# A change to a kernel

A Trainium2 kernel in raw Bass. Each change is traced through the code before it is run; then its result is given, and at the end why.

## The inputs

From the reference program:

~~~python
kernel_name = 'mk_decoder_postln_d1_seqx_r4_ef8fb2'
~~~

The reference program's inputs, by name, type and shape:

~~~text
x: float32 [16, 256, 256]
ctx_1024: float32 [16, 77, 256]
L0_attn_in_w: float32 [512, 256]
L0_attn_in_b: float32 [512]
L0_attn_conv_w: float32 [512, 1, 4]
L0_attn_conv_b: float32 [512]
L0_attn_xp_w: float32 [32, 512]
L0_attn_xp_b: float32 [32]
L0_attn_out_w: float32 [256, 16]
L0_attn_out_b: float32 [256]
L0_xattn_gamma_media: float32 [256]
L0_xattn_beta_media: float32 [256]
L0_xattn_gamma_lat: float32 [256]
L0_xattn_beta_lat: float32 [256]
L0_xattn_Wq: float32 [256, 1024]
L0_xattn_bq: float32 [1024]
L0_xattn_Wkv: float32 [256, 2048]
L0_xattn_bkv: float32 [2048]
L0_xattn_Wo: float32 [1024, 256]
L0_xattn_bo: float32 [256]
L0_ffn_expert_embeddings: float32 [8, 256]
L0_ffn_first_linear: float32 [8, 512, 256]
L0_ffn_second_linear: float32 [8, 256, 512]
~~~

## The kernel

This version passes the check below. Parts that the changes do not touch are left out, as marked.

~~~python
from contextlib import ExitStack
import numpy as np
import concourse.bass as bass
from concourse import mybir
F32 = mybir.dt.float32
F32R = mybir.dt.float32r
U32 = mybir.dt.uint32
ALU = mybir.AluOpType
ACT = mybir.ActivationFunctionType
AX = mybir.AxisListType
P = 128
B, S, D = 16, 256, 256
CTX = 77
H, DH = 8, 128
INNER = H * DH
DI, NST, TAPS = 512, 16, 4
E, I = 8, 512
NTOK = B * S
CAP = NTOK // E
EPS = 1e-5
KD = D // P
NT = S // P
NC = DI // P
KEYS = S + CTX
KCOL = KEYS + KEYS % 2
KT = 3
KROWS = [P, P, CTX]
ROW = D + 4
ST = CAP // P
QSCALE = float(DH) ** -0.5
S0, T0, AVB, WOB, G0, NG = 0, 2, 3, 4, 5, 3
V_INB, V_CW, V_CB, V_BQ, V_BK, V_BV = 0, 4, 20, 24, 32, 40
V_GM, V_BM, V_GL, V_BL, V_N = 48, 50, 52, 54, 56
UNITS = [
    [("k", 1, "att"), ("in", 0, "nxt"), ("q", 1, "att")],
    [("k", 2, "att"), ("v", 2, "att"), ("in", 1, "nxt")],
    [("k", 3, "att"), ("v", 3, "att"), ("q", 2, "att")],
    [("k", 4, "att"), ("v", 4, "att"), ("ctxT", 0, "nxt")],
    [("k", 5, "att"), ("q", 3, "att"), ("xp", 0, "nxt"), ("x2T", 0, "prv")],
    [("k", 6, "att"), ("v", 5, "att"), ("op", 0, "nxt"), ("dots", 0, "prv")],
    [("k", 7, "att"), ("ln", 0, "nxt")],
    [("k", 0, "nxt"), ("cum", 0, "prv"), ("q", 0, "nxt"), ("v", 0, "nxt"), ("v", 1, "nxt")],
]
TURN_AT = [1, 2, 1, 2, 1, 2, 2, 2]
FLAT = [u for slot in UNITS for u in slot]
assert len(FLAT) % NG == 0
def need(eng, sem, value):
    if isinstance(value, int) and value <= 0:
        return
    eng.wait_ge(sem, value)
def at(b, value):
    return isinstance(b, int) and b == value
def build(nc, x, xT, ctxt, in_w, xp_w, out_w, vecs, vec16, Wq, Wkv, Wo, bo, emb, W1, W2, out):
    slots = nc.dram_tensor("slots", (E * CAP + 4 * P, ROW), F32).ap()
    accd = nc.dram_tensor("accd", (NTOK + CAP, D), F32).ap()
    top = ExitStack()
    with top:
        def sb(name, shape, dt=F32, where=top):
            return where.enter_context(nc.sbuf_tensor(name, shape, dt))
        def sem(name):
            return top.enter_context(nc.semaphore(name))
        ps = top.enter_context(nc.psum_tensor("ps", [P, 8, 512], F32))
        ident = sb("ident", [P, P])
        powm = sb("powm", [P, 4])
        raw = sb("raw", [P, 2, 1024])
        MIXER = (("hp", [P, NC, S + TAPS - 1]),
                 ("cv", [P, NC, S]),
                 ("th", [P, NC, S]),
                 ("inw", [P, KD, DI]), ("xts", [P, KD, S]), ("xs", [P, NT, D]))
        mixer = ExitStack()
        hp, cv, th, inw, xts, xs = [sb(name, shape, F32, mixer) for name, shape in MIXER]
        mixer.close()
        w1_hi0 = sb("w1_hi0", [P, KD * I], F32R)
        w1_lo0 = sb("w1_lo0", [P, KD * I], F32R)
        w2_hi0 = sb("w2_hi0", [P, I // P * D], F32R)
        w2_lo0 = sb("w2_lo0", [P, I // P * D], F32R)
        xsl0 = sb("xsl0", [P, ST, ROW])
        assert sum(int(np.prod(shape[1:])) for _, shape in MIXER) <= 2 * KD * I + 2 * I // P * D + ST * ROW
        one = ExitStack()
        def s1(name, shape, dt=F32):
            return sb(name, shape, dt, one)
        w_hi = s1("w_hi", [P, 4, 2048], F32R)
        w_lo = s1("w_lo", [P, 4, 2048], F32R)
        xpr = s1("xpr", [P, NC, 2 * NST])
        xpw = s1("xpw", [P, NC, 80])
        oww = s1("oww", [NST + 1, D])
        vec = s1("vec", [P, V_N])
# ... lines 88 to 93 left out
        trash = s1("trash", [P, NT, 2])
        tokf = s1("tokf", [P, NT])
        cvec = s1("cvec", [P, D])
        initr = s1("initr", [P, ST, ROW])
# ... lines 98 to 141 left out
        c_rs = s1("c_rs", [P, NT])
        xrow = s1("xrow", [P, NT, ROW])
        x2T = s1("x2T", [P, KD, S])
        m8 = s1("m8", [P, NT, 8])
        i8 = s1("i8", [P, NT, 8], U32)
        idxf = s1("idxf", [P, NT, 2])
        mask = s1("mask", [P, NT, 2, E])
        dd = s1("dd", [P, NT])
        w2u = s1("w2u", [P, NT])
        den = s1("den", [P, NT])
        wgt = s1("wgt", [P, NT, 2])
        gate = s1("gate", [P, NT])
        tot = s1("tot", [P, NT, E])
        seen = s1("seen", [P, NT, E])
        prod = s1("prod", [P, NT * 2, E])
        rank = s1("rank", [P, NT, 2])
# ... lines 158 to 163 left out
        def s2(name, shape, dt=F32):
            return sb(name, shape, dt, two)
# ... lines 166 to 181 left out
        LR = 4
        LC = NTOK // (P * LR)
# ... lines 184 to 194 left out
        w_hi_set, w_lo_set, xpw_set = sem("w_hi_set"), sem("w_lo_set"), sem("xpw_set")
# ... lines 196 to 215 left out
        kvh_set, kvl_set = sem("kvh_set"), sem("kvl_set")
        xb_set, cst_set, cmv_set, cvv_set, crs_set, x2_set, x2_st = (
            sem("xb_set"), sem("cst_set"), sem("cmv_set"), sem("cvv_set"), sem("crs_set"), sem("x2_set"), sem("x2_st"))
        x2T_mm, x2T_set, dots_mm, m8_set, i8_set, idx_set, mask_set, dd_set, w2u_set, den_set, w1_set = (
            sem("x2T_mm"), sem("x2T_set"), sem("dots_mm"), sem("m8_set"), sem("i8_set"), sem("idx_set"),
            sem("mask_set"), sem("dd_set"), sem("w2u_set"), sem("den_set"), sem("w1_set"))
        route_step, tot_set, cum_mm, seen_set, prod_set, rank_set, slot_set, sc_done = (
            sem("route_step"), sem("tot_set"), sem("cum_mm"), sem("seen_set"), sem("prod_set"), sem("rank_set"),
            sem("slot_set"), sem("sc_done"))
        w1r_ld, w2r_ld, xsl_ld = sem("w1r_ld"), sem("w2r_ld"), [sem("xsl_ld0"), sem("xsl_ld1")]
# ... lines 226 to 230 left out
        fx_ld, fst_set, fmv_set, fvv_set, frs_set, fnm_set, fy_set, out_st = (
            [sem(f"fx_ld{i}") for i in range(LC)], sem("fst_set"), sem("fmv_set"), sem("fvv_set"), sem("frs_set"),
            sem("fnm_set"), sem("fy_set"), sem("out_st"))
        def need_apart(eng, sem, value):
            need(eng, sem, value)
            if not isinstance(value, int):
                eng.sem_inc(passed, 1)
        def freed(name, idx, b):
            return {
                "k": (kl_set, 8 * b + idx + 1), "q": (ql_set, 4 * b + idx + 1), "v": (vl_set, 6 * b + idx + 1),
                "in": (hp_set, 2 * b + idx + 1), "ctxT": (cxf_set, b + 1), "xp": (inp_set, b + 1),
                "op": (xa_set, b + 1), "ln": (lnf_set, 2 * b + 2), "x2T": (x2T_set, b + 1),
                "dots": (i8_set, 2 * b + 2), "cum": (prod_set, b + 1),
            }[name]
        def batch_of(who, b):
            return {"att": b, "nxt": b + 1, "prv": b - 1}[who]
        def units(slot, have):
            at = sum(len(u) for u in UNITS[:slot])
            return [(*u, at + n) for n, u in enumerate(UNITS[slot]) if u[2] in have]
        def before(place, b, have, had):
            for n in range(place - NG, -1, -NG):
                if FLAT[n][2] in have:
                    return freed(FLAT[n][0], FLAT[n][1], batch_of(FLAT[n][2], b))
            for n in range(len(FLAT) - NG + place % NG, -1, -NG):
                if FLAT[n][2] in had:
                    return freed(FLAT[n][0], FLAT[n][1], batch_of(FLAT[n][2], b - 1))
            return None
        def bank(place):
            return ps[:, G0 + place % NG, :]
        def bodies(eng, body):
            nxt, prv, att = {"nxt"}, {"prv"}, {"att"}
            body(-1, 1, nxt, set())
            body(0, 0, att | nxt, nxt)
            with eng.Fori(0, (B - 2) // 2) as i:
                for u in range(2):
                    body(2 * i + 1 + u, (1 + u) % 2, att | nxt | prv, att | nxt if u == 0 else att | nxt | prv)
            body(B - 1, (B - 1) % 2, att | prv, att | nxt | prv)
            body(B, B % 2, prv, att | prv)
        def ap(t):
            return t.bitcast(F32)
# ... lines 271 to 276 left out
        CHUNKS = [(wkv_v[k][:, 0:INNER], 1, k) for k in range(KD)]
# ... lines 278 to 281 left out
        SPLIT_AT = [[], [], [], [], [0, 1, 2], [3, 4], [5], [6, 7]]
        def staged(c):
            return staging[:, c, :] if c < 6 else raw[:, c - 6, :]
        def wpart(w, which, k, lo_col, n):
            return w[:, which, 1024 * k + lo_col:1024 * k + lo_col + n]
        block = top.enter_context(nc.Block())
        @block.sync
        def _(sp):
# ... lines 290 to 308 left out
            def body(b, par, have, had):
                if "nxt" in have and not at(b, -1):
                    a = b + 1
                    need(sp, in_mm, 2 * a)
# ... lines 313 to 317 left out
                if at(b, 0):
# ... lines 319 to 321 left out
                    sp.dma_start(w2r, W2[0]).then_inc(w2r_ld, 16)
                if "prv" in have:
                    c = b - 1
                    need(sp, x2_set, 2 * c + 2)
                    sp.dma_start(acc_rows[bass.ds(c, 1)].rearrange("o p t d -> (o p) t d"),
                                 xrow[:, :, 0:D]).then_inc(x2_st, 16)
            bodies(sp, body)
            sp.wait_ge(wl_set, 2)
            sp.dma_start(w1r, W1[1]).then_inc(w1r_ld, 16)
            sp.dma_start(w2r, W2[1]).then_inc(w2r_ld, 16)
            sp.wait_ge(seen_set, 2 * B)
            sp.wait_ge(rank_set, B)
            sp.wait_ge(x2_st, 16 * B)
# ... lines 335 to 360 left out
        def _(pe):
            def three(dst, hi1, lo1, hi2, lo2, first, last):
                pe.matmul(dst, hi1, lo2, start=first, stop=False, skip_group_check=True)
                pe.matmul(dst, lo1, hi2, start=False, stop=False, skip_group_check=True)
                return pe.matmul(dst, hi1, hi2, start=False, stop=last, skip_group_check=True)
            def scores(b, h):
                n = 8 * b + h
                need(pe, kl_set, n + 1)
                if h % 2 == 0:
                    need(pe, ql_set, 4 * b + h // 2 + 1)
                need(pe, exp_set, 2 * n)
                for t in range(NT):
                    c = (h % 2) * S + t * P
                    last = three(ps[:, S0 + t, 0:KCOL], q_hi[:, h // 2 % 2, c:c + P], q_lo[:, h // 2 % 2, c:c + P],
                                 k_hi[:, h % 2, :], k_lo[:, h % 2, :], True, True)
                last.then_inc(s_mm, 1)
# ... lines 377 to 390 left out
            def weighted(m, h, vdone):
                need(pe, pTl_set, 2 * m + 2)
                need(pe, vl_set, vdone)
                for j in range(KT):
                    r, c = KROWS[j], slice(h * DH, (h + 1) * DH)
                    last = three(ps[:, AVB, 0:S], v_hi[0:r, j, c], v_lo[0:r, j, c], pT_hi[0:r, j, :], pT_lo[0:r, j, :],
                                 j == 0, j == KT - 1)
                last.then_inc(av_mm, 1)
            def project(m, h):
                need(pe, oTl_set, m + 1)
                for t in range(NT):
                    c = slice(t * P, (t + 1) * P)
                    last = three(ps[:, WOB, t * D:(t + 1) * D], oT_hi[:, h % 2, c], oT_lo[:, h % 2, c],
                                 w_hi[:, 3, h * D:(h + 1) * D], w_lo[:, 3, h * D:(h + 1) * D],
                                 h == 0 and t == 0, h == H - 1)
                last.then_inc(wo_mm, 1)
            def unit(name, idx, bb, par, g):
# ... lines 408 to 487 left out
            def body(b, par, have, had):
                for h in range(H):
# ... lines 490 to 501 left out
                    for i, (name, idx, who, place) in enumerate(units(h, have) + [(None,) * 4]):
# ... lines 503 to 509 left out
                        if free := before(place, b, have, had):
                            need(pe, *free)
                        if at(b, -1) and name == "k":
                            pe.wait_ge(zero_set, 1)
                        if at(b, -1) and name in "kqv":
                            pe.wait_ge(w_lo_set, {"k": 2, "q": 4, "v": 6}[name])
                        unit(name, idx, batch_of(who, b), par if who == "att" else 1 - par, bank(place))
                    if at(b, -1) and h == 4:
                        pe.wait_ge(bvb_set, 1)
                        pe.wait_ge(small_ld, 64)
# ... lines 520 to 532 left out
            def rows(e, u, loaded):
                need(pe, xsl_ld[u], loaded)
                need(pe, xtl_set, 2 * e)
                for k in range(KD):
                    for s in range(ST):
                        last = pe.transpose(ps[:, k, s * P:(s + 1) * P], xsl[u][:, s, k * P:(k + 1) * P], ident[:])
                    last.then_inc(xt_mm, 1)
            def inner(e, u):
                need(pe, xtl_set, 2 * e + 2)
                need(pe, wl_set, 2 * e + 2)
                for i in range(I // P):
                    need(pe, hl_set, 4 * e - 3 + i)
                    for k in range(KD):
                        c = slice(k * I + i * P, k * I + (i + 1) * P)
                        last = three(ps[:, 2 + i, :], w1_hi[u][:, c], w1_lo[u][:, c], xs_hi[:, k, :], xs_lo[:, k, :],
                                     k == 0, k == KD - 1)
                    last.then_inc(h_mm, 1)
            def outer(e, u):
                for pair in range(ST // 2):
                    need(pe, yo_set, 4 * e - 2 + 2 * pair)
                    for i in range(I // P):
                        if pair == 0:
                            need(pe, hl_set, 4 * e + i + 1)
                        for half in range(2):
                            s = 2 * pair + half
                            c = slice(i * D, (i + 1) * D)
                            last = three(ps[:, 6 + pair, half * D:(half + 1) * D], h_hi[:, i, s * P:(s + 1) * P],
                                         h_lo[:, i, s * P:(s + 1) * P], w2_hi[u][:, c], w2_lo[u][:, c],
                                         i == 0 and half == 0, i == I // P - 1)
                    last.then_inc(o_mm, 1)
            rows(0, 0, 16)
# ... lines 564 to 576 left out
        def _(act):
            IDN = ACT.Identity
            def unit(name, idx, bb, par, g):
# ... lines 580 to 640 left out
                if name == "dots":
                    need(act, dd_set, bb + 1)
                    need(act, slot_set, bb)
                    act.activation(w2u[:], dd[:], ACT.Exp).then_inc(w2u_set, 1)
            def parts(e, u):
                need(act, w1r_ld, 16 * e + 16)
                need(act, h_mm, 4 * e - 4)
                act.activation(w1_hi[u][:], w1r, ACT.Copy).then_inc(wh_set, 1)
                need(act, w2r_ld, 16 * e + 16)
                need(act, o_mm, 2 * e - 2)
                act.activation(w2_hi[u][:], w2r, ACT.Copy).then_inc(wh_set, 1)
            def tanh_half(b, u):
                a = b + 1
                need(act, cv_set, 4 * a + 2 * u + 2)
                need(act, xp_mm, a)
                act.activation(th[:, 2 * u:2 * u + 2, :], cv[:, 2 * u:2 * u + 2, :], ACT.Tanh,
                               scale=0.5).then_inc(th_set, 1)
# ... lines 658 to 660 left out
            def body(b, par, have, had):
                for h in range(H):
                    n = 8 * b + h
                    here = "att" in have
                    prev = here if h else "prv" in have
                    prev2 = here if h > 1 else "prv" in have
                    if prev2:
                        need(act, av_mm, n - 1)
# ... lines 669 to 678 left out
                    for name, idx, who, place in todo[:here]:
                        unit(name, idx, batch_of(who, b), par if who == "att" else 1 - par, bank(place))
                    if prev:
                        need(act, av_mm, n - 1)
# ... lines 683 to 686 left out
                        act.activation(pT_hi[0:CTX, 2, :], ps[0:CTX, T0 + 1, 0:S], ACT.Copy).then_inc(pTh_set, 1)
                    if h == 2 and "nxt" in have:
                        tanh_half(b, 0)
                    for name, idx, who, place in todo[here:]:
                        unit(name, idx, batch_of(who, b), par if who == "att" else 1 - par, bank(place))
                    if h == 3 and "nxt" in have:
                        tanh_half(b, 1)
                    for c in SPLIT_AT[h] if at(b, -1) else ():
                        _, which, half = CHUNKS[c]
                        act.wait_ge(raw_ld[c], 16)
                        act.activation(w_hi[:, which, 1024 * half:1024 * (half + 1)], staged(c),
                                       ACT.Copy, scale=1.0 if which else QSCALE).then_inc(w_hi_set, 1)
                    if at(b, B - 1) and h == 0:
                        act.wait_ge(xp_mm, B)
                        parts(0, 0)
            bodies(act, body)
            def xparts(e):
                for k in range(KD):
                    need(act, xt_mm, 2 * e + k + 1)
                    need(act, h_mm, 4 * e)
                    act.activation(xs_hi[:, k, :], ps[:, k, :], ACT.Copy).then_inc(xth_set, 1)
            def relu(e):
                for i in range(I // P):
                    need(act, h_mm, 4 * e + i + 1)
                    need(act, o_mm, 2 * e)
                    act.activation(h_hi[:, i, :], ps[:, 2 + i, :], ACT.Relu).then_inc(hh_set, 1)
            def result(e, u):
                need(act, wsl_set, e + 1)
                need(act, add_done, 64 * (e - 1))
                for s in range(ST):
                    if s % 2 == 0:
                        need(act, o_mm, 2 * e + s // 2 + 1)
                    act.activation(yo[u][:, s, :], ps[:, 6 + s // 2, (s % 2) * D:(s % 2 + 1) * D], ACT.Copy,
                                   scale=wsl[u][:, s:s + 1]).then_inc(yo_set, 1)
# ... lines 721 to 740 left out
        def _(dve):
            def minus(dst, src, hi):
                return dve.tensor_tensor(dst, src, ap(hi), ALU.subtract)
            def unit(name, idx, bb, par, g):
# ... lines 745 to 764 left out
                if name == "xp":
                    need(dve, e1_set, bb + 1)
                    dve.tensor_scalar(ut[:], g[32:32 + NST, 0:S], 0.5, v16[:, 1:2], ALU.mult,
                                      ALU.add).then_inc(ut_set, 1)
                    need(dve, th2_set, bb + 1)
                    dve.scalar_tensor_tensor(out=gt[:], in0=th2[:], scalar=1.0, in1=ut[:], op0=ALU.add,
                                             op1=ALU.mult).then_inc(gt_set, 1)
                    need(dve, gt_set, bb + 1)
                    dve.scalar_tensor_tensor(out=inp[:], in0=gt[:], scalar=0.25, in1=g[64:64 + NST, 0:S],
                                             op0=ALU.mult, op1=ALU.mult).then_inc(inp_set, 1)
                    need(dve, dec_set, bb + 1)
                    need(dve, inp_set, bb + 1)
                    need(dve, op_mm, bb)
                    dve.tensor_tensor_scan(ys[0:NST, :], dec[:], inp[:], 0.0, ALU.mult, ALU.add).then_inc(ys_set, 1)
                if name == "op":
                    need(dve, op_mm, bb + 1)
# ... lines 781 to 786 left out
                    for t in range(NT):
                        need_apart(dve, ast_set, 2 * bb + t + 1)
                        dve.bn_aggr(a_mv[:, t, :], a_st[:, t, :]).then_inc(amv_set, 1)
                    need(dve, amv_set, 2 * bb + 2)
                    dve.tensor_scalar(a_vv[:, 0, :], a_mv[:, :, 1], 1.0, EPS, ALU.mult, ALU.add).then_inc(avv_set, 1)
                    dve.tensor_scalar(a_vv[:, 1, :], a_mv[:, :, 1], 1.0 + EPS, EPS * EPS, ALU.mult,
                                      ALU.add).then_inc(avv_set, 1)
                if name == "dots":
                    need(dve, slot_set, bb)
                    need_apart(dve, dots_mm, bb + 1)
                    for t in range(NT):
                        dve.max(m8[:, t, :], g[:, t * E:(t + 1) * E]).then_inc(m8_set, 1)
                    for t in range(NT):
                        need_apart(dve, m8_set, 2 * bb + t + 1)
                        dve.max_index(i8[:, t, :], m8[:, t, :], g[:, t * E:(t + 1) * E]).then_inc(i8_set, 1)
                    dve.tensor_tensor(dd[:], m8[:, :, 1], m8[:, :, 0], ALU.subtract).then_inc(dd_set, 1)
                    need(dve, i8_set, 2 * bb + 2)
                    dve.tensor_copy(idxf[:], i8[:, :, 0:2]).then_inc(idx_set, 1)
                    need(dve, idx_set, bb + 1)
                    dve.tensor_tensor(mask[:], iota8[:].unsqueeze(1).unsqueeze(1).broadcast_to([P, NT, 2, E]),
                                      idxf[:].unsqueeze(3).broadcast_to([P, NT, 2, E]),
                                      ALU.is_equal).then_inc(mask_set, 1)
                if name == "cum":
                    need(dve, cum_mm, bb + 1)
                    cum = g[:, 0:NT * E].rearrange("p (t e) -> p t e", e=E)
                    dve.tensor_tensor(prod[:].rearrange("p (t c) e -> p t c e", c=2),
                                      cum.unsqueeze(2).broadcast_to([P, NT, 2, E]), mask[:],
                                      ALU.mult).then_inc(prod_set, 1)
                    need(dve, prod_set, bb + 1)
                    dve.tensor_reduce(rank[:].rearrange("p t c -> p (t c)"), prod[:], AX.X,
                                      ALU.add).then_inc(rank_set, 1)
            def tap(a, ct, k):
                w = vec[:, V_CW + 4 * ct + k:V_CW + 4 * ct + k + 1]
                need(dve, tap_set[ct], 3 * a + k)
                op = dve.scalar_tensor_tensor(out=cv[:, ct, :], in0=hp[:, ct, k:k + S], scalar=w, in1=cv[:, ct, :],
                                              op0=ALU.mult, op1=ALU.add)
                if k < TAPS - 1:
                    op.then_inc(tap_set[ct], 1)
                else:
                    op.then_inc(cv_set, 1)
            def silu(a, u):
                need(dve, th_set, 2 * a + u + 1)
                o = (slice(None), slice(2 * u, 2 * u + 2), slice(None))
                dve.scalar_tensor_tensor(out=th[o], in0=th[o], scalar=1.0, in1=cv[o], op0=ALU.add,
                                         op1=ALU.mult).then_inc(h2_set, 1)
            dve.wait_ge(vec_ld, 16)
            dve.tensor_scalar(vec[:, V_BQ:V_BQ + H], vec[:, V_BQ:V_BQ + H], QSCALE, None, ALU.mult).then_inc(bq_set, 1)
            dve.wait_ge(xpr_ld, 16)
            dve.memset(xpw[:], 0.0).then_inc(xpw_set, 1)
# ... lines 836 to 848 left out
            def parts(e, u):
                need(dve, wh_set, 2 * e + 1)
                minus(w1_lo[u][:], w1r, w1_hi[u][:]).then_inc(wl_set, 1)
                need(dve, wh_set, 2 * e + 2)
                minus(w2_lo[u][:], w2r, w2_hi[u][:]).then_inc(wl_set, 1)
            def context_stats(b, par):
                need(dve, ctx_ld, 16 * b + 32)
                dve.bn_stats(x_st[:], cxs[:]).then_inc(xst_set, 1)
                need_apart(dve, xst_set, b + 2)
                dve.bn_aggr(x_mv[:], x_st[:]).then_inc(xmv_set, 1)
                need(dve, xmv_set, b + 2)
                dve.tensor_scalar(x_vv[:], x_mv[:, 1:2], EPS, None, ALU.add).then_inc(xvv_set, 1)
            def context_hi(b, par):
                need(dve, cxf_set, b + 2)
                need(dve, k_mm, 8 * b)
                dve.tensor_copy(kv_hi[1 - par][:, :, S:KEYS], full[:, :, S:KEYS]).then_inc(kvh_set, 1)
            def latents(b, par):
                need(dve, ars_set, b + 2)
                need(dve, ln_mm, b + 1)
                for t in range(NT):
                    dve.tensor_scalar(lnp[:, t, :], xa[:, t, :], a_mv[:, t, 0:1], a_rs[:, 1, t:t + 1],
                                      ALU.subtract, ALU.mult).then_inc(lnp_set, 1)
            def latents_hi(b, par):
                for k in range(KD):
                    need(dve, lnf_set, 2 * b + 3 + k)
                    dve.tensor_copy(kv_hi[1 - par][:, k, 0:S], full[:, k, 0:S]).then_inc(kvh_set, 1)
                need(dve, kvh_set, 3 * b + 6)
                minus(kv_lo[1 - par][:, 1, 0:S], full[:, 1, 0:S], kv_hi[1 - par][:, 1, 0:S]).then_inc(kvl_set, 1)
            def residual(b, par):
                need(dve, wo_mm, 8 * b)
                need(dve, x1_set, b)
                dve.tensor_tensor(xb[:].rearrange("p t d -> p (t d)"), ps[:, WOB, :],
                                  x1[1 - par][:].rearrange("p t d -> p (t d)"), ALU.add).then_inc(xb_set, 1)
            def residual_stats(b, par):
                need(dve, xb_set, b)
                for t in range(NT):
                    dve.bn_stats(c_st[:, t, :], xb[:, t, :]).then_inc(cst_set, 1)
                for t in range(NT):
                    need_apart(dve, cst_set, 2 * b - 1 + t)
                    dve.bn_aggr(c_mv[:, t, :], c_st[:, t, :]).then_inc(cmv_set, 1)
                need(dve, cmv_set, 2 * b)
                dve.tensor_scalar(c_vv[:], c_mv[:, :, 1], EPS, None, ALU.add).then_inc(cvv_set, 1)
            def first_weight(b, par):
                need(dve, w2u_set, b)
                dve.tensor_scalar(den[:], w2u[:], 1.0, None, ALU.add).then_inc(den_set, 1)
                need(dve, den_set, b)
                dve.reciprocal(wgt[:, :, 0], den[:]).then_inc(w1_set, 1)
            def t_(ct, k):
                return "nxt", lambda b, par: tap(b + 1, ct, k)
            STEPS_AT = {
                (0, "A"): [("nxt", context_stats)],
                (0, "D"): [t_(0, 1), t_(1, 1)],
                (1, "A"): [t_(0, 2)],
                (1, "B"): [t_(1, 2)],
                (1, "C"): [t_(0, 3)],
                (1, "D"): [t_(1, 3), ("prv", residual)],
                (2, "A"): [t_(2, 1)],
                (2, "B"): [t_(3, 1)],
                (2, "C"): [("prv", residual_stats), ("nxt", lambda b, par: silu(b + 1, 0))],
                (2, "D"): [t_(2, 2)],
                (3, "A"): [t_(3, 2)],
                (3, "B"): [t_(2, 3)],
                (3, "C"): [t_(3, 3)],
                (4, "A"): [("nxt", lambda b, par: silu(b + 1, 1))],
                (4, "C"): [("nxt", context_hi)],
                (6, "A"): [("prv", first_weight), ("nxt", latents)],
                (6, "D"): [("nxt", latents_hi)],
            }
            def steps(b, par, h, place, have):
                for who, step in STEPS_AT.get((h, place), ()):
                    if who in have:
                        step(b, par)
            def body(b, par, have, had):
                for h in range(H):
                    n = 8 * b + h
                    here = "att" in have
                    prev = here if h else "prv" in have
                    prev2 = here if h > 1 else "prv" in have
                    if here:
                        need(dve, s_mm, n + 1)
                        dve.tensor_reduce(nmx[:, h % 2, :], ps[:, S0:S0 + NT, 0:KEYS], AX.X, ALU.max,
                                          negate=True).then_inc(nmx_set, 1)
                    if prev2:
                        need(dve, oTh_set, n - 1)
                        minus(oT_lo[:, h % 2, :], ps[:, AVB, 0:S], oT_hi[:, h % 2, :]).then_inc(oTl_set, 1)
                    steps(b, par, h, "A", have)
                    if here:
                        need(dve, exp_set, 2 * n + 2)
                        dve.reciprocal(rinv[:, h % 2, :], rsum[:, h % 2, :]).then_inc(rinv_set, 1)
                    steps(b, par, h, "B", have)
                    todo = units(h, have)
                    for name, idx, who, place in todo[:here]:
                        unit(name, idx, batch_of(who, b), par if who == "att" else 1 - par, bank(place))
                    if prev:
                        need(dve, pTh_set, 2 * n - 1)
                        minus(pT_lo[:, 0:2, :].rearrange("p j s -> p (j s)"), ps[:, T0, :],
                              pT_hi[:, 0:2, :].rearrange("p j s -> p (j s)")).then_inc(pTl_set, 1)
                        need(dve, pTh_set, 2 * n)
                        minus(pT_lo[0:CTX, 2, :], ps[0:CTX, T0 + 1, 0:S], pT_hi[0:CTX, 2, :]).then_inc(pTl_set, 1)
                    steps(b, par, h, "C", have)
                    if at(b, B) and h == 3:
                        dve.wait_ge(x2_st, 16 * (B - 1))
                        dve.wait_ge(sc_done, 64 * (B - 1))
                        dve.wait_ge(crs_set, B)
                        for t in range(NT):
                            dve.tensor_scalar(xrow[:, t, 0:D], xb[:, t, :], c_mv[:, t, 0:1], c_rs[:, t:t + 1],
                                              ALU.subtract, ALU.mult).then_inc(x2_set, 1)
                    for name, idx, who, place in todo[here:]:
                        unit(name, idx, batch_of(who, b), par if who == "att" else 1 - par, bank(place))
                    steps(b, par, h, "D", have)
                    if at(b, B - 1) and h == 0:
                        parts(0, 0)
                    for c in SPLIT_AT[h] if at(b, -1) else ():
                        _, which, half = CHUNKS[c]
                        o = (slice(None), which, slice(1024 * half, 1024 * (half + 1)))
                        dve.wait_ge(w_hi_set, c + 1)
                        dve.scalar_tensor_tensor(out=w_lo[o], in0=staged(c), scalar=1.0 if which else QSCALE,
                                                 in1=ap(w_hi[o]), op0=ALU.mult, op1=ALU.subtract).then_inc(w_lo_set, 1)
                    if at(b, -1) and h == 1:
                        dve.tensor_copy(bvb, vec[:, V_BV:V_BV + H].unsqueeze(2).broadcast_to([P, H, P])
                                        ).then_inc(bvb_set, 1)
                    if at(b, -1) and h == 6:
                        dve.wait_ge(cvec_mm, 1)
                        dve.tensor_copy(cvec[:], ps[:, AVB, 0:D]).then_inc(cvec_set, 1)
            bodies(dve, body)
            def xparts(e):
                for k in range(KD):
                    need(dve, xth_set, 2 * e + k + 1)
                    minus(xs_lo[:, k, :], ps[:, k, :], xs_hi[:, k, :]).then_inc(xtl_set, 1)
            def relu(e):
                for i in range(I // P):
                    need(dve, hh_set, 4 * e + i + 1)
                    dve.scalar_tensor_tensor(out=h_lo[:, i, :], in0=ps[:, 2 + i, :], scalar=0.0, in1=ap(h_hi[:, i, :]),
                                             op0=ALU.max, op1=ALU.subtract).then_inc(hl_set, 1)
            def weights(e, u, half):
# ... lines 984 to 988 left out
                dve.scalar_tensor_tensor(out=wa[:], in0=xsl[u][:, :, D + 3], scalar=ef[:], in1=xsl[u][:, :, D + 1],
                                         op0=ALU.is_equal, op1=ALU.mult).then_inc(wab_set, 1)
                dve.scalar_tensor_tensor(out=wb[:], in0=xsl[u][:, :, D + 3], scalar=ef[:], in1=xsl[u][:, :, D + 2],
                                         op0=ALU.not_equal, op1=ALU.mult).then_inc(wab_set, 1)
                need(dve, wab_set, 2 * e + 2)
                dve.tensor_tensor(wsl[u][:], wa[:], wb[:], ALU.add).then_inc(wsl_set, 1)
                dve.tensor_scalar(ef[:], ef[:], 1.0, None, ALU.add).then_inc(ef_set, 1)
            dve.wait_ge(xsl_ld[0], 16)
            dve.memset(ef[:], 0.0).then_inc(ef_set, 1)
# ... lines 998 to 1010 left out
            for c in range(LC + 1):
                if c < LC:
                    dve.wait_ge(fx_ld[c], 16)
                    for r in range(LR):
                        last = dve.bn_stats(f_st[:, c, r, :], fx[:, c, r, :])
                    last.then_inc(fst_set, 1)
                if c:
                    dve.wait_ge(frs_set, c)
                    dve.scalar_tensor_tensor(out=f_nm[:, c - 1, :], in0=f_mv[:, c - 1, :, 0], scalar=-1.0,
                                             in1=f_rs[:, c - 1, :], op0=ALU.mult, op1=ALU.mult).then_inc(fnm_set, 1)
                if c < LC:
                    dve.wait_ge(fst_set, c + 1)
                    for r in range(LR):
                        last = dve.bn_aggr(f_mv[:, c, r, :], f_st[:, c, r, :])
                    last.then_inc(fmv_set, 1)
                    dve.wait_ge(fmv_set, c + 1)
                    dve.tensor_scalar(f_vv[:, c, :], f_mv[:, c, :, 1], EPS, None, ALU.add).then_inc(fvv_set, 1)
        @block.gpsimd
        def _(pool):
            pool.memset(ident[:], 0.0).then_inc(route_step, 1)
            pool.memset(upper[:], 1.0).then_inc(route_step, 1)
            pool.memset(ones[:], 1.0)
            pool.memset(powm[:], -0.5)
            pool.memset(seen[:], 0.0)
            pool.memset(initr[:], 0.0).then_inc(initr_set, 1)
            pool.iota(iota8[:], [[1, E]], 0, 0, allow_small_or_imprecise_dtypes=True)
            pool.iota(trash[:].rearrange("p t c -> p (t c)"), [[P, 2 * NT]], E * CAP, 1,
                      allow_small_or_imprecise_dtypes=True)
            pool.iota(tokf[:], [[P, NT]], 0, 1, allow_small_or_imprecise_dtypes=True)
            pool.wait_ge(route_step, 2)
            pool.affine_select(out=ident[:], in_=ident[:], compare_op=ALU.not_equal, fill=1.0, base=0,
                               pattern=[[-1, P]], channel_multiplier=1)
            pool.affine_select(out=upper[:], in_=upper[:], compare_op=ALU.is_ge, fill=0.0, base=0,
                               pattern=[[1, P]], channel_multiplier=-1).then_inc(const_set, 1)
            pool.wait_ge(initr_set, 1)
            pool.iota(initr[:, :, D], [[P, ST]], NTOK, 1, allow_small_or_imprecise_dtypes=True).then_inc(initr_set, 1)
            STEPS = 11
            def body(b, par, have, had):
                for h in range(H):
                    n = 8 * b + h
                    if h == 1 and "nxt" in have:
                        a = b + 1
                        need(pool, xvv_set, a + 1)
                        pool.tensor_tensor(x_rs[:], x_vv[:], powm[0:CTX, 0:1], ALU.pow).then_inc(xrs_set, 1)
                        need(pool, ctx_mm, a)
                        need_apart(pool, xrs_set, a + 1)
                        pool.tensor_scalar(cxn[:], cxs[:], x_mv[:, 0:1], x_rs[:], ALU.subtract,
                                           ALU.mult).then_inc(cxn_set, 1)
                    if h == 6 and "prv" in have:
                        need(pool, w1_set, b)
                        pool.tensor_tensor(wgt[:, :, 1], w2u[:], wgt[:, :, 0], ALU.mult).then_inc(route_step, 1)
                        r = 2 + STEPS * (b - 1)
                        need_apart(pool, route_step, r + 1)
                        pool.tensor_scalar(gate[:], wgt[:, :, 1], 0.0, None, ALU.is_gt).then_inc(route_step, 1)
                        need(pool, route_step, r + 2)
                        need(pool, mask_set, b)
                        pool.tensor_tensor(mask[:, :, 1, :], mask[:, :, 1, :],
                                           gate[:].unsqueeze(2).broadcast_to([P, NT, E]), ALU.mult
                                           ).then_inc(route_step, 1)
                        need_apart(pool, route_step, r + 3)
                        pool.tensor_tensor(tot[:], mask[:, :, 0, :], mask[:, :, 1, :], ALU.add).then_inc(tot_set, 1)
                        need(pool, tot_set, b)
                        need(pool, seen_set, 2 * b - 2)
                        pool.tensor_tensor(seen[:, 1, :], seen[:, 0, :], tot[:, 0, :], ALU.add).then_inc(seen_set, 1)
                        pool.tensor_copy(xrow[:, :, D], tokf[:])
                        pool.tensor_copy(xrow[:, :, D + 1:D + 3], wgt[:])
                        pool.tensor_copy(xrow[:, :, D + 3], idxf[:, :, 0]).then_inc(route_step, 1)
                        need_apart(pool, route_step, r + 4)
                        pool.tensor_scalar(tokf[:], tokf[:], float(S), 0.0, ALU.add, ALU.add)
                    if "att" in have:
                        need_apart(pool, rinv_set, n + 1)
                        for t in range(NT):
                            pool.tensor_scalar(prob[:, h % 2, t, 0:KEYS], prob[:, h % 2, t, 0:KEYS],
                                               rinv[:, h % 2, t:t + 1], 1.0, ALU.mult, ALU.mult).then_inc(norm_set, 1)
                    if h == 2 and "prv" in have:
                        need(pool, cvv_set, b)
                        pool.tensor_tensor(c_rs[:], c_vv[:], powm[:, 0:NT], ALU.pow).then_inc(crs_set, 1)
                    if h == 3 and "prv" in have:
                        need(pool, x2_st, 16 * (b - 1))
                        need(pool, sc_done, 64 * (b - 1))
                        need_apart(pool, crs_set, b)
                        for t in range(0 if at(b, B) else NT):
                            pool.tensor_scalar(xrow[:, t, 0:D], xb[:, t, :], c_mv[:, t, 0:1], c_rs[:, t:t + 1],
                                               ALU.subtract, ALU.mult).then_inc(x2_set, 1)
                    if "nxt" in have:
                        a = b + 1
                        if h == 4:
                            need(pool, kvh_set, 3 * a + 1)
                            pool.tensor_tensor(kv_lo[1 - par][:, :, S:KEYS], full[:, :, S:KEYS],
                                               ap(kv_hi[1 - par][:, :, S:KEYS]), ALU.subtract).then_inc(kvl_set, 1)
                        if h == 5:
                            need(pool, avv_set, 2 * a + 2)
                            pool.tensor_tensor(a_rs[:].rearrange("p c t -> p (c t)"),
                                               a_vv[:].rearrange("p c t -> p (c t)"), powm[:],
                                               ALU.pow).then_inc(ars_set, 1)
                        if h == 6:
                            need(pool, kvh_set, 3 * a + 2)
                            pool.tensor_tensor(kv_lo[1 - par][:, 0, 0:S], full[:, 0, 0:S],
                                               ap(kv_hi[1 - par][:, 0, 0:S]), ALU.subtract).then_inc(kvl_set, 1)
                        if h == 7:
                            for t in range(NT):
                                pool.tensor_scalar(x1[1 - par][:, t, :], xa[:, t, :], a_mv[:, t, 0:1],
                                                   a_rs[:, 0, t:t + 1], ALU.subtract, ALU.mult).then_inc(x1p_set, 1)
                            need(pool, x1p_set, 2 * a + 2)
                            need(pool, cvec_set, 1)
                            pool.tensor_tensor(x1[1 - par][:], x1[1 - par][:],
                                               cvec[:].unsqueeze(1).broadcast_to([P, NT, D]),
                                               ALU.add).then_inc(x1_set, 1)
                    if h == 7 and "prv" in have:
                        r = 2 + STEPS * (b - 1) + 4
                        need(pool, cum_mm, b)
                        need(pool, seen_set, 2 * b - 1)
                        pool.tensor_tensor(seen[:, 0, :], seen[:, 1, :], tot[:, 1, :], ALU.add).then_inc(seen_set, 1)
                        need_apart(pool, rank_set, b)
                        pool.tensor_scalar(keep[:], rank[:], float(CAP), None, ALU.is_le).then_inc(route_step, 1)
                        pool.tensor_scalar(slot_a[:], idxf[:], float(CAP), -1.0, ALU.mult,
                                           ALU.add).then_inc(route_step, 1)
                        need(pool, route_step, r + 2)
                        pool.tensor_tensor(keep[:, :, 1], keep[:, :, 1], gate[:], ALU.mult).then_inc(route_step, 1)
                        pool.tensor_tensor(slot_b[:], slot_a[:], rank[:], ALU.add).then_inc(route_step, 1)
                        need(pool, route_step, r + 4)
                        pool.tensor_tensor(slot_a[:], slot_b[:], trash[:], ALU.subtract).then_inc(route_step, 1)
                        need(pool, route_step, r + 5)
                        pool.tensor_tensor(slot_b[:], slot_a[:], keep[:], ALU.mult).then_inc(route_step, 1)
                        need(pool, route_step, r + 6)
                        pool.tensor_tensor(slot_a[:], slot_b[:], trash[:], ALU.add).then_inc(route_step, 1)
                        need_apart(pool, route_step, r + 7)
                        pool.tensor_copy(slot_u[:], slot_a[:].rearrange("p t c -> p (t c)")).then_inc(slot_set, 1)
                        need_apart(pool, slot_set, b)
                        need(pool, init_st, 16 * (E + 1))
                        for t in range(NT):
                            for c in range(2):
                                pool.indirect_dma_start(
                                    slots, bass.IndirectOffsetOnAxis(slot_u[:, 2 * t + c:2 * t + c + 1], 0),
                                    xrow[:, t, :], None).then_inc(sc_done, 16)
            bodies(pool, body)
            def add(e, u):
                need(pool, tku_set, e + 1)
                need(pool, add_done, 64 * e)
                for s in range(ST):
                    need_apart(pool, yo_set, 4 * e + s + 1)
                    pool.indirect_dma_start(accd, bass.IndirectOffsetOnAxis(tku[u][:, s:s + 1], 0), yo[u][:, s, :],
                                            None, compute_op=ALU.add).then_inc(add_done, 16)
            add(0, 0)
            with pool.Fori(1, E // 2) as i:
                add(2 * i - 1, 1)
                add(2 * i, 0)
            add(E - 1, 1)
            for c in range(LC):
                pool.wait_ge(fvv_set, c + 1)
                pool.tensor_tensor(f_rs[:, c, :], f_vv[:, c, :], powm[:, 0:LR], ALU.pow).then_inc(frs_set, 1)
def kernel(**inputs):
    import concourse.bacc as bacc
    from concourse.bass_utils import run_bass_kernel_spmd
    g = {k: np.asarray(v) for k, v in inputs.items()}
    def cols(v):
        return v.reshape(-1, P).T
    def blocks(m):
        return m.reshape(-1, P, m.shape[-1]).transpose(1, 0, 2)
# ... lines 1170 to 1175 left out
    laid = {
# ... lines 1177 to 1180 left out
        "xp_w": blocks(g["L0_attn_xp_w"].T),
        "out_w": np.concatenate([g["L0_attn_out_w"].T, g["L0_attn_out_b"][None, :]], axis=0),
        "vecs": vecs,
        "vec16": g["L0_attn_xp_b"].reshape(2, NST).T,
        "Wq": g["L0_xattn_Wq"],
        "Wkv": g["L0_xattn_Wkv"],
        "Wo": g["L0_xattn_Wo"],
        "bo": g["L0_xattn_bo"][None, :],
        "emb": blocks(g["L0_ffn_expert_embeddings"].T),
        "W1": g["L0_ffn_first_linear"].transpose(0, 2, 1).reshape(E, KD, P, I).transpose(0, 2, 1, 3).reshape(E, P, KD * I),
# ... lines 1191 to 1195 left out
    for name, a in laid.items():
        a = np.ascontiguousarray(a)
        arrays[f"in_{name}"] = a
        args[name] = nc.dram_tensor(f"in_{name}", a.shape, mybir.dt.from_np(a.dtype), kind="ExternalInput").ap()
    out = nc.dram_tensor("out_0", (NTOK, D), F32, kind="ExternalOutput").ap()
# ... lines 1201 to 1204 left out
~~~

## The check

Each version is built for the chip and then run in the instruction-level simulator with its race detector on. The run must end, and the outputs must be finite and agree with the reference within bounds. A version can fail by a data race, a semaphore race, a deadlock, NaN or inf, wrong values, a read of memory that it has not written, or a refusal by the build. The simulator fills memory that was never written with NaN and refuses most reads of bytes that still belong to an earlier tile.

## Change 1, to the kernel above

~~~diff
--- before.py
+++ after.py
@@ -39,7 +39,7 @@
     [("k", 5, "att"), ("q", 3, "att"), ("xp", 0, "nxt"), ("x2T", 0, "prv")],
     [("k", 6, "att"), ("v", 5, "att"), ("op", 0, "nxt"), ("dots", 0, "prv")],
     [("k", 7, "att"), ("ln", 0, "nxt")],
-    [("k", 0, "nxt"), ("cum", 0, "prv"), ("q", 0, "nxt"), ("v", 0, "nxt"), ("v", 1, "nxt")],
+    [("k", 0, "nxt"), ("q", 0, "nxt"), ("cum", 0, "prv"), ("v", 0, "nxt"), ("v", 1, "nxt")],
 ]
 TURN_AT = [1, 2, 1, 2, 1, 2, 2, 2]
 FLAT = [u for slot in UNITS for u in slot]
~~~

### Trace

1. One hunk, in `UNITS[7]`: `("q", 0, "nxt")` moves ahead of `("cum", 0, "prv")`. It alters two places in `FLAT`, hence their banks from `bank(place)`, the waits from `before`, and the unit order on PE and DVE. Buffers, shapes and counts stay.

2. Places. Slot lengths are 3,3,3,3,4,4,2,5, total 27, so the assert with NG=3 holds. Slot 7 starts at 22: k0=22, q0=23, cum=24, v0=25, v1=26. The bank is 5 + place % 3. q0 moves from bank 5 to bank 7, and cum from bank 7 to bank 5.

3. Is q0 safe in bank 7? Place 23 looks back to 20 (k7 att), wait `kl_set`. In body -1 that is absent, 17 (v5 att) too, and 14 (xp nxt) gives `inp_set` 1. v1 at place 26 now looks back to 23 and waits `ql_set, 4*b+idx+1` with batch b+1. Covered in every body that has nxt.

4. Does cum wait correctly for bank 5? With nxt present, place 24 finds 21 (ln), `lnf_set` at 2(b+1)+2. In bodies 15 and 16 places 21 and 18 (nxt) are absent, so 15 (x2T prv) gives `x2T_set` at b. Both are the last bank-5 users there. This side is sound.

5. Could the order deadlock? DVE at h=7 runs k0, the pT_lo subtractions, q0, cum, v0, v1. PE issues k0, q0, cum, v0, v1, with the turn by `TURN_AT[7] = 2` presumably now between q0 and cum. Pool does its head-7 normalisation before `need(pool, cum_mm, b)`, and `tot_set` comes from its h=6 work. No printed cycle appears.

6. Who waits for cum to leave bank 5? The next user is place 0, k1 att, in the following body. `before(0, ...)` has an empty first loop and then scans 24, 21, 18, ... against `had`.
 - Body 0: `had` = {nxt}; 24 is prv, skipped; 21 gives `lnf_set` 2. Body -1 had no cum, so this is right.
 - Body 1 (i=0, u=0): `had` = att|nxt; 24 skipped, 21 gives ln. Body 0 had no cum either.
 - Body 2 (u=1): `had` includes prv, so 24 gives `prod_set` at (b-1)-1+1 = 1. Right.
 - Body 3 (i=1, u=0): emitted from the same code as body 1, with `had` still att|nxt. It waits `lnf_set` only. Body 2 did run cum, in bank 5.

7. Was that hidden before? Place 24 used to be q0 nxt, which is in att|nxt, so body 3 waited `ql_set`. cum at 23 sat in bank 7, where v1 at 26 followed it in the same body and waited for it by `prod_set`. The reduced `had` was harmless because no prv unit was the last of its bank. Now one is.

8. Does something else order DVE's `prod` read before k1's matmul in body 3? DVE reads `cum = g[:, 0:NT * E]` and increments `prod_set`. Between cum and body 3's k1, PE waits for v0 on place 22 (`kl_set`), for v1 on place 23 (`ql_set`). q0 now precedes cum in DVE's program, so neither implies the read. `scores(3, 0)` needs `kl_set` 25, `ql_set` 13 and `exp_set` 48, all obtainable without cum's read. `weighted` for head 6 of batch 2 needs `pTl_set`, issued on DVE before cum. PE never waits for v0's release before place 1 (pred 25) or v1's before place 2.

9. Could a `project` stand before k1? It needs `oTl_set`, and body 3's DVE oT_lo work follows cum, which would order the read. PE lines 490 to 501 and 503 to 509 (parts of body) and the unit's own waits are left out, so this stays open. The `Fori` as printed shows no barrier between engines.

10. Effect. k1 writes bank 5 on PE while DVE may read the same bank and partitions. The Trainium skill's PSUM page says two engines on one bank and quadrant at once is an unarbitrated collision and needs a semaphore guard. Pool's `seen` update waits `cum_mm` and is no help to the read.

11. Weighing. Banks, counts and progress otherwise hold. The missing wait occurs at bodies 3, 5, ..., 13, first at body 3. The printed waits leave PE's k1 unordered after DVE's cum read; only an unseen wait could close it. Forecast: a data race on bank 5, ahead of any wrong rank value it could cause.

Verdict before the run: it fails with a data race (chance of passing: 19 in 100).

### Result

The version failed with a data race.

~~~text
PsumBankConflict: PSUM bank conflict (core 0): PE WRITE(ps) and the earlier DVE READ(ps) both use PSUM bank 5, partitions 0-31, and nothing orders them: the earlier instruction is DVE instruction #375 and engine PE is only synchronized with DVE instructions through #374.
Prior Instruction I-5364 : DVE TensorTensor wait:S[cum_mm]>=R[DVE_tmp_4691] out=[dt.float32@prod_set:[[32, 128], [1, 32]]] in=[dt.float32@ps_set+2560:[[4096, 128], [8, 2], [0, 2], [1, 8]], dt.float32@mask_set:[[32, 128], [1, 32]]] op=AluOpType.mult  update:S[prod_set]++1
Current Instruction I-860 :  PE Matmult wait:S[kvl_set]>=R[PE_tmp_857] out=[dt.float32@ps_set+2560:[[4096, 128], [1, 334]]] in=[dt.float32r@kv_lo1_set:[[668, 128], [1, 334]], dt.float32r@w_hi_set+2176:[[8192, 128], [1, 128]]] start_tensor_calc=True stop_tensor_calc=False tile_size=(128, 128) tile_position=(0, 0) 
~~~

## Trying a fix

Steps 6 to 8 found this fault. The earlier instruction is DVE's `prod` TensorTensor (#375, wait `cum_mm`), reading `ps_set+2560`, bank 5. The current one is PE's k1 Matmult. PE is synchronized with DVE only through #374, and `had` without "prv" omits `prod_set` at place 0.

~~~diff
--- before.py
+++ after.py
@@ -510,4 +510,6 @@
                         if free := before(place, b, have, had):
                             need(pe, *free)
+                        if place == 0 and "prv" in have and "prv" not in had:
+                            need(pe, prod_set, b - 1)
                         if at(b, -1) and name == "k":
                             pe.wait_ge(zero_set, 1)
~~~

In the u = 0 bodies k1 now also waits for `prod_set` at b - 1: 0 in body 1, 2 in body 3, as many as the earlier cums. The `lnf_set` wait stays. DVE's cum precedes the release of v0, which PE awaits at place 1 anyway, and the next `prod_set` increment follows this wait, so neither deadlock nor semaphore race is expected. Left-out PE lines remain a small risk. Chance of passing: 90 in 100.

The patched version passed the check.

The run confirms that the added `prod_set` wait closes the reported conflict and brings no deadlock or semaphore race in the simulator; the patched version was not run on a chip. This cures the fault and keeps q0 ahead of `cum`. It gives up the overlap of k1 with `cum`'s read. That PE "awaits" v0's release "at place 1 anyway" holds, but its position after `cum` on DVE rests on left-out unit lines.

## Why change 1 failed

The rule is that the next writer of a bank must be ordered after its last reader where the two are on different engines and share a quadrant, and in a loop body emitted once this must hold for every iteration. `bodies` gives the u = 0 body a `had` without prv, so from body 3 on it leaves out the `cum` of the body before. Before the change, v1 waited for `cum` within the same body, and the next body's k1 waited for q0 instead. A chip can be harmed: by the Trainium skill's PSUM page, a write and a read that overlap in one bank and quadrant raise error 1004, and the read mostly returns wrong data.

The trace in hindsight. The forecast was right. Step 6 decided it, with body 3's `had` lacking prv; step 8 supplied the other half, that with q0 ahead of `cum` the `ql_set` wait no longer covers the read. The result settles step 9's doubt: no `project` or unseen wait orders the read before k1. Step 5's place of the turn rested on left-out lines and a guess. The patched version passes with the wait that step 6 found missing.

To carry over. When units that rotate through PSUM banks are reordered in a table whose waits come from a reduced history set, find for each bank's last reader the generated wait of the next writer and any later work on the reader's queue that the writer's engine waits for before that write. If neither orders the write after the read, add a wait that does, as the patch does with `prod_set`.
